# A change to a kernel

A Trainium2 kernel in raw Bass. Each change is traced through the code before it is run; then its result is given, and at the end why.

## The inputs

From the reference program:

~~~python
kernel_name = 'mk_adj_preln_d4_adj_r2_d3ea9e'
~~~

The reference program's inputs, by name, type and shape:

~~~text
x: float32 [8, 1024, 256]
adj: float32 [8, 1024, 1024]
L0_gnn_Wq_w: float32 [256, 256]
L0_gnn_Wq_b: float32 [256]
L0_gnn_Wk_w: float32 [256, 256]
L0_gnn_Wk_b: float32 [256]
L0_gnn_Wv_w: float32 [256, 256]
L0_gnn_Wv_b: float32 [256]
L1_gnn_w: float32 [256, 256]
L2_gnn_W: float32 [256, 512]
L3_gnn_Wv: float32 [256, 256]
L3_gnn_bv: float32 [256]
L3_gnn_aw: float32 [512, 1]
L3_gnn_ab: float32 [1]
L3_gnn_Wk: float32 [3, 256, 256]
L3_gnn_bk: float32 [3, 256]
~~~

## The kernel

This version passes the check below.

~~~python
from contextlib import ExitStack
import concourse.bass as bass
from concourse import mybir
F32 = mybir.dt.float32
F32R = mybir.dt.float32r
ALU = mybir.AluOpType
ACT = mybir.ActivationFunctionType
P = 128
B, N, D = 8, 1024, 256
NB = N // P
FB = D // P
CH = 512
BPC = CH // P
NT = NB * (N // CH)
NV = NT // 2
RW = D + 2
ACCS = 4
S_BANK = 4
HRING = 3
R3_RING = 3
RING = 3
LN_EPS, DEG_EPS, SUM_EPS = 1e-5, 1e-6, 1e-12
LNS = 4 * NB
RES = 5 * NB
ENDS = {0: BPC, BPC: BPC + 1, BPC + 1: NB}
DEN = NB + len(ENDS)
RDEN = 2 * len(ENDS) + 1
L0, L1, L2, L3A, L3B = (NB * k for k in range(5))
BLOCKS_PE = "O4 T0 O5 T1 J0 O6 T2 J1 T3 J2 O7 T4 J3 T5 J4 F0 T6 J5 F1 T7 J6 F2 J7 F3 F4 F5 F6 F7"
BLOCKS_ACT = "N0 H0 N1 N2 H1 R0 N3 H2 R1 N4 H3 R2 N5 H4 R3 N6 H5 R4 H6 R5 N7 H7 R6 R7"
BLOCKS_DVE = ("X0 S0 X1 S1 X2 S2 H0 X3 S3 H1 X4 S4 R0 H2 R1 X5 S5 H3 X6 S6 R2 H4 R3 X7 S7 H5 R4 H6 R5 "
              "H7 R6 R7 Q0")
WEIGHTS_PE = ("O4 T0 O5 T1 J0 O6 T2 J1 I0 T3 J2 T4 I1 O7 J3 I2 T5 I3 G0 J4 G1 T6 J5 I4 T7 J6 G2 I5 J7 "
              "G3 I6 G4 I7 G5 V0 G6 V1 V2 V3 G7 V4 V5 V6 V7")
WEIGHTS_ACT = ("N0 H0 N1 N2 H1 R0 N3 H2 R1 N4 H3 R2 N5 H4 R3 N6 C0 N7 H5 G0 R4 H6 E0 H7 G1 R5 R6 E1 W0 "
               "G2 R7 E2 C1 W1 G3 G4 E3 W2 G5 E4 W3 E5 W4 G6 E6 W5 G7 E7 W6 W7 K0 K1 K2 K3")
WEIGHTS_DVE = ("X0 S0 X1 S1 X2 S2 H0 X3 S3 H1 X4 S4 R0 H2 R1 X5 S5 H3 X6 S6 R2 H4 X7 S7 R3 L0 H5 R4 H6 "
               "L1 H7 P0 R5 R6 L2 P1 R7 L3 P2 L4 P3 L5 P4 L6 P5 L7 P6 D0 Y0 Y1 Y2 Y3 P7")
WEIGHTS_POOL = ("N0 N1 N2 N3 R0 N4 R1 N5 R2 N6 R3 N7 R4 R5 W0 R6 R7 W1 W2 W3 W4 W5 W6 W7 S0 S1 S2 S3 S4 "
                "K4 K5 K6 K7 S5 S6 S7 B0 B1")
TAIL_PE = "E0 E1 T4 E2 T5 E3 J4 T6 J5 T7 F4 J6 F5 J7 F6 F7"
TAIL_ACT = "N4 N5 H4 N6 H5 N7 R4 H6 R5 H7 R6 R7"
TAIL_DVE = "X4 S4 X5 X6 S5 X7 S6 S7 H4 H5 R4 H6 R5 H7 R6 R7"
FIRST_ACT = "N0 N1 N2 H0 H1 N3 H2 N4 H3 N5 H4 N6 H5 N7 H6 H7"
LAST_PE = "T0 T1 E0 E1 E2 T2 E3 T3 F4 T4 F5 T5 F6 T6 F7 T7 O4 t0 t1 O5 t2 O6 t3 O7"
LAST_ACT = "N0 N1 N2 H0 H1 K4 K5 K6 K7 N3 H2 N4 H3 N5 H4 N6 H5 N7 H6 H7 t0 t1 t2 t3"
LAST_DVE = ("S0 S1 S2 K0 K1 K2 K3 S3 S4 D4 Y4 D5 Y5 H0 Y6 Y7 H1 S5 H2 S6 H3 S7 H4 H5 H6 X0 H7 X1 X2 "
            "X3 X4 t0 t1 X5 t2 X6 t3 X7")
def gnn_program(nc, x_d, adjT_d, Wq_d, Wk_d, bq_d, bk_d, WvT_d, bv_d, w1_d, w2_d,
                wv3T_d, bv3_d, aw_d, ab_d, wk2_d, wk10_d, bk3_d, out_d):
    ctx = ExitStack()
    with ctx:
        def sb(name, shape, dt=F32):
            return ctx.enter_context(nc.sbuf_tensor(name, shape, dt))
        def sem(name):
            return ctx.enter_context(nc.semaphore(name))
        KB = 1024
        base = -(-nc.sbuf_base // 32) * 32
        sb("slab", [P, 108 * KB // 4])
        def at(name, shape, dt, off):
            return nc.alloc_sbuf_tensor_at(name, shape, dt, offset=base + off)
        a_hi = at("a_hi", [P, NB, N], F32R, 0)
        a_lo = at("a_lo", [P, NB, N], F32R, 32 * KB)
        a_work = at("a_work", [P, NB, N], F32, 32 * KB)
        t_hi = at("t_hi", [P, FB, N], F32R, 64 * KB)
        t_lo = at("t_lo", [P, FB, N], F32R, 72 * KB)
        terms = at("terms", [P, 7, BPC, D], F32, 64 * KB)
        G1, OWN = 0, 5
        si = at("si", [P, N], F32, 72 * KB)
        si2 = at("si2", [P, N], F32, 76 * KB)
        r3 = at("r3", [P, R3_RING, D + 2], F32, 80 * KB)
        p_hi = at("p_hi", [P, RING, CH], F32R, 80 * KB)
        p_lo = at("p_lo", [P, RING, CH], F32R, 86 * KB)
        p_work = at("p_work", [P, RING, CH], F32, 86 * KB)
        ht_hi = at("ht_hi", [P, FB, N], F32R, 92 * KB)
        ht_lo = at("ht_lo", [P, FB, N], F32R, 100 * KB)
        wq_raw = at("wq_raw", [P, FB, D], F32, 0)
        wk_raw = at("wk_raw", [P, FB, D], F32, 2 * KB)
        wv_raw = at("wv_raw", [P, FB, D], F32, 32 * KB)
        w1_raw = at("w1_raw", [P, FB, D], F32, 34 * KB)
        wv3_raw = at("wv3_raw", [P, FB, D], F32, 8 * KB)
        wk2_raw = at("wk2_raw", [P, FB, D], F32, 36 * KB)
        w2_raw = at("w2_raw", [P, FB, 2 * D], F32, 38 * KB)
        wk10_raw = at("wk10_raw", [P, FB, 2 * D], F32, 42 * KB)
        bk3_raw = at("bk3_raw", [P, 3, D], F32, 46 * KB)
        bq_raw = at("bq_raw", [P, FB], F32, 23 * KB)
        bk_raw = at("bk_raw", [P, FB], F32, 23 * KB + 32)
        bv3_raw = at("bv3_raw", [P, FB], F32, 23 * KB + 64)
        aw_raw = at("aw_raw", [P, 2, FB], F32, 23 * KB + 96)
        ab_raw = at("ab_raw", [P, 1], F32, 23 * KB + 128)
        bb = at("bb", [P, 2, FB], F32, 23 * KB + 160)
        aws = at("aws", [P, FB], F32, 23 * KB + 192)
        ones = at("ones", [P, P], F32, 24 * KB)
        sums = at("sums", [P, 2], F32, 25 * KB)
        bk_two = at("bk_two", [P, D], F32, 49 * KB)
        x_in = sb("x_in", [P, NB, D])
        x = sb("x", [P, NB, D])
        r_hi = [sb(f"r{k}_hi", [P, NB, RW], F32R) for k in range(2)]
        r_lo = [sb(f"r{k}_lo", [P, NB, RW], F32R) for k in range(2)]
        adj_in = sb("adj_in", [P, 2, 2, CH])
        wm = [sb(f"wm_{s}", [P, FB, D], F32R) for s in ("hi", "lo")]
        wv = [sb(f"wv_{s}", [P, FB, RW], F32R) for s in ("hi", "lo")]
        w1 = [sb(f"w1_{s}", [P, FB, D], F32R) for s in ("hi", "lo")]
        w2 = [sb(f"w2_{s}", [P, FB, 2 * D], F32R) for s in ("hi", "lo")]
        wk2 = [sb(f"wk2_{s}", [P, FB, RW], F32R) for s in ("hi", "lo")]
        wk10 = [sb(f"wk10_{s}", [P, FB, 2 * D], F32R) for s in ("hi", "lo")]
        bv_row = sb("bv_row", [P, D])
        bk_row = sb("bk_row", [P, D])
        h = sb("h", [P, HRING, D])
        u = sb("u", [P, 2, D])
        ident = sb("ident", [P, P])
        bn = sb("bn", [P, NB, 6])
        mv = sb("mv", [P, NB, 2])
        ve = sb("ve", [P, NB])
        rstd = sb("rstd", [P, NB])
        nmr = sb("nmr", [P, NB])
        minus_half = sb("minus_half", [P, 1])
        tc = sb("tc", [P, FB])
        g0 = sb("g0", [P, 1])
        s0 = sb("s0", [P, 1])
        g = sb("g", [P, NB])
        sj8 = sb("sj8", [P, NB])
        sj2 = sb("sj2", [P, NB])
        den = sb("den", [P, NB])
        rden = sb("rden", [P, NB])
        ps = ctx.enter_context(nc.psum_tensor("ps", [P, 8, CH], F32))
        passed_sp, passed_v, passed_p = sem("passed_sp"), sem("passed_v"), sem("passed_p")
        w_loaded, w_more_loaded = sem("w_loaded"), sem("w_more_loaded")
        x_loaded, stored = sem("x_loaded"), sem("stored")
        adj_loaded = [sem("adj_loaded0"), sem("adj_loaded1")]
        setup_v, setup_p, setup_a, setup_pe = sem("setup_v"), sem("setup_p"), sem("setup_a"), sem("setup_pe")
        bn_done, mv_done = sem("bn_done"), sem("mv_done")
        ve_done, rstd_done, nmr_done = sem("ve_done"), sem("rstd_done"), sem("nmr_done")
        xb_done = sem("xb_done")
        h_done, hthi_done = sem("h_done"), sem("hthi_done")
        tr_done = sem("tr_done")
        htlo_done = sem("htlo_done")
        pj_done, rhi_done, rlo_done = sem("pj_done"), sem("rhi_done"), sem("rlo_done")
        tp_done, thi_done, tlo_done = sem("tp_done"), sem("thi_done"), sem("tlo_done")
        s_done, exp_done, mul_done = sem("s_done"), sem("exp_done"), sem("mul_done")
        phi_done, plo_done, pv_done = sem("phi_done"), sem("plo_done"), sem("pv_done")
        ahi_done, alo_done = sem("ahi_done"), sem("alo_done")
        res_done, res_read = sem("res_done"), sem("res_read")
        den_done, rden_done, x2_done, out_done = sem("den_done"), sem("rden_done"), sem("x2_done"), sem("out_done")
        si_done, si_read = sem("si_done"), sem("si_read")
        leaky_done, e3_done = sem("leaky_done"), sem("e3_done")
        mul3_done, whi_done, wlo_done = sem("mul3_done"), sem("whi_done"), sem("wlo_done")
        r3_done, sj_done = sem("r3_done"), sem("sj_done")
        gh_done, g1_done, own_done = sem("gh_done"), sem("g1_done"), sem("own_done")
        ghi_done, glo_done, glo_late_done = sem("ghi_done"), sem("glo_done"), sem("glo_late_done")
        SETUP_BB = 2 + 2 + 1 + 3
        SETUP_T = SETUP_BB + (2 + 1 + 2) * FB
        SETUP_V = SETUP_T + 2 * FB + 4
        SETUP_P = 3 + 5 + 2
        WEIGHTS = ((wv, wv_raw), (w1, w1_raw), (w2, w2_raw), (wk2, wk2_raw), (wk10, wk10_raw))
        R_OF = {L0: 0, L1: 1, L2: 0, L3A: 1, L3B: 0}
        N_W, N_W_MORE = 8, 7
        def tr_bank(l, j):
            return 7 if j % 2 == 0 or (l == 1 and j < BPC) else 5
        def pj_bank(l, j):
            if l == 0:
                return (6, 7)[j % 2]
            return 6 if j % 2 == 0 or (l == 1 and j < BPC) else 4
        def last_use(bank, l, j):
            q = l * NB + j
            return next((p + 1 for p in range(q - 1, -1, -1) if bank(*divmod(p, NB)) == bank(l, j)), 0)
        T_BANKS = (7, 5, 7, 5)
        SI_BANKS = (0, 1)
        GH_BANKS = (2, 3, 7, 6, 5, 4, 7, 6)
        NEXT = 4
        def term(which, j):
            return terms[:, which + j // BPC, j % BPC]
        def bank_of(k):
            return slice(k.start % ACCS, k.start % ACCS + k.stop - k.start)
        def blk(j):
            return slice(j * P, (j + 1) * P)
        def pair(v):
            c, m = v // (NB // 2), v % (NB // 2) * 2
            return slice(m, m + 2), chunk(c)
        def chunk(c):
            return slice(c * CH, (c + 1) * CH)
        block = ctx.enter_context(nc.Block())
        @block.sync
        def _(sp):
            def halves(w):
                return w.rearrange("(a p) n -> p a n", p=P)
            def load_x(i):
                sp.dma_start(x_in[:], x_d[bass.ds(i, 1)].rearrange("b (j p) d -> p (b j) d", p=P)
                             if not isinstance(i, int) else
                             x_d[i].rearrange("(j p) d -> p j d", p=P)).then_inc(x_loaded, 16)
            def load_adj(i, s):
                c, pair_of = s % 8 // 4, s % 4
                src = adjT_d[i] if isinstance(i, int) else adjT_d[bass.ds(i, 1)]
                if isinstance(i, int):
                    src = src.rearrange("(a m p) n -> a p m n", m=2, p=P)[pair_of][:, :, chunk(c)]
                else:
                    src = src.rearrange("b (a m p) n -> a p (b m) n", m=2, p=P)[pair_of][:, :, chunk(c)]
                sp.dma_start(adj_in[:, s % 2], src).then_inc(adj_loaded[s % 2], 16)
            def freed(i, s):
                if s <= 9:
                    sp.wait_ge(mul_done, i * NT + 2 * (s - 1))
                    sp.sem_inc(passed_sp, 1)
                    sp.wait_ge(alo_done, i * NV + s - 1)
                else:
                    sp.wait_ge(mul3_done, i * NV + s - 9)
                sp.sem_inc(passed_sp, 1)
            def graph(i, more):
                for s in range(2, 8):
                    freed(i, s)
                    load_adj(i, s)
                sp.wait_ge(res_read, i * RES + L1)
                sp.sem_inc(passed_sp, 1)
                load_x(i + 1 if more else i)
                for s in range(8, 16):
                    freed(i, s)
                    load_adj(i, s)
                if more:
                    for s in range(16, 18):
                        freed(i, s)
                        load_adj(i + 1, s - 16)
            for dst, src in (
                (wk_raw[:], halves(Wk_d)), (wq_raw[:], halves(Wq_d)), (bq_raw[:], bq_d), (bk_raw[:], bk_d),
                (wv3_raw[:], halves(wv3T_d)), (bv3_raw[:], bv3_d), (aw_raw[:], aw_d),
                (ab_raw[:], ab_d.partition_broadcast(P)),
            ):
                sp.dma_start(dst, src).then_inc(w_loaded, 16)
            load_x(0)
            for k, (dst, src) in enumerate((
                (wv_raw[:], halves(WvT_d)), (bv_row[:], bv_d.partition_broadcast(P)),
                (w1_raw[:], halves(w1_d)), (w2_raw[:], halves(w2_d)), (wk2_raw[:], halves(wk2_d)),
                (wk10_raw[:], halves(wk10_d)), (bk3_raw[:], bk3_d.partition_broadcast(P)),
            )):
                sp.dma_start(dst, src).then_inc(w_more_loaded, 16)
                if k == 1:
                    for s in range(2):
                        load_adj(0, s)
            with sp.Fori(0, B - 1) as i:
                graph(i, True)
            graph(B - 1, False)
        @block.gpsimd
        def _(pool):
            gp = nc.gpsimd
            gp.memset(ident[:], 0.0).then_inc(setup_p, 1)
            gp.memset(minus_half[:], -0.5).then_inc(setup_p, 1)
            pool.wait_ge(setup_p, 2)
            gp.affine_select(out=ident[:], in_=ident[:], compare_op=ALU.not_equal, fill=1.0, base=0,
                             pattern=[[-1, P]], channel_multiplier=1).then_inc(setup_p, 1)
            def rstds(i, l, j):
                q = l * NB + j + 1
                pool.wait_ge(mv_done, i * LNS + q)
                pool.sem_inc(passed_p, 1)
                gp.tensor_scalar(ve[:, j:j + 1], mv[:, j, 1:2], LN_EPS, 1.0, ALU.add, ALU.mult).then_inc(ve_done, 1)
                pool.wait_ge(ve_done, i * LNS + q)
                gp.tensor_tensor(rstd[:, j:j + 1], ve[:, j:j + 1], minus_half[:], ALU.pow).then_inc(rstd_done, 1)
                pool.wait_ge(rstd_done, i * LNS + q)
                pool.sem_inc(passed_p, 1)
                gp.tensor_scalar(nmr[:, j:j + 1], mv[:, j, 0:1], rstd[:, j:j + 1], -1.0,
                                 ALU.mult, ALU.mult).then_inc(nmr_done, 1)
            def split_adj(i, v):
                mb, n = pair(v)
                pool.wait_ge(ahi_done, i * NV + v + 1)
                gp.tensor_tensor(a_lo[:, mb, n], adj_in[:, v % 2], a_hi[:, mb, n].bitcast(F32),
                                 ALU.subtract).then_inc(alo_done, 1)
            def w_split(i, v):
                mb, n = pair(v)
                pool.wait_ge(whi_done, i * NV + v + 1)
                gp.tensor_tensor(a_lo[:, mb, n], a_work[:, mb, n], a_hi[:, mb, n].bitcast(F32),
                                 ALU.subtract).then_inc(wlo_done, 1)
            def split_r(i, j):
                pool.wait_ge(rhi_done, i * LNS + 3 * NB + j + 1)
                gp.tensor_tensor(r_lo[1][:, j, 0:D], r3[:, j % R3_RING, 0:D], r_hi[1][:, j, 0:D].bitcast(F32),
                                 ALU.subtract).then_inc(rlo_done, 1)
            def own3(i, c):
                pool.wait_ge(g1_done, i * NB + (c + 1) * BPC)
                gp.tensor_tensor(terms[:, OWN + c], terms[:, OWN + c],
                                 bk_row[:].unsqueeze(1).broadcast_to([P, BPC, D]), ALU.add).then_inc(own_done, 1)
            def split_g(i, j):
                pool.wait_ge(ghi_done, i * NB + j + 1)
                gp.tensor_tensor(r_lo[0][:, j, 0:D], term(G1, j), r_hi[0][:, j, 0:D].bitcast(F32),
                                 ALU.subtract).then_inc(glo_late_done, 1)
            for j in range(NB):
                rstds(0, 0, j)
            steps = [3]
            def link(ins):
                steps[0] += 1
                ins.then_inc(setup_p, 1)
                pool.wait_ge(setup_p, steps[0])
            pool.wait_ge(w_more_loaded, 16 * N_W_MORE)
            for k, ((hi, lo), raw) in enumerate(WEIGHTS):
                width = raw.shape[2]
                pool.wait_ge(setup_a, k + 1)
                link(gp.tensor_tensor(lo[:, :, 0:width], raw[:], hi[:, :, 0:width].bitcast(F32), ALU.subtract))
            link(gp.tensor_tensor(bk_two[:], bk3_raw[:, 0], bk3_raw[:, 1], ALU.add))
            link(gp.tensor_tensor(bk_row[:], bk_two[:], bk3_raw[:, 2], ALU.add))
            assert steps[0] == SETUP_P
            with pool.Fori(0, B) as i:
                for v in range(NV):
                    split_adj(i, v)
                    for j in range(2 * v, min(2 * v + 2, NB)):
                        pool.wait_ge(h_done, i * LNS + j + 1)
                        gp.tensor_tensor(x_in[:, j], x_in[:, j], bv_row[:], ALU.add).then_inc(xb_done, 1)
                    for j in {4: (0, 1, 2), 5: (3,)}.get(v, ()):
                        rstds(i, 1, j)
                for j in range(BPC, NB):
                    rstds(i, 1, j)
                for j in range(NB):
                    rstds(i, 2, j)
                for what, j in WEIGHTS_POOL.split():
                    if what == "S":
                        rstds(i, NEXT, int(j))
                    else:
                        {"N": lambda i, j: rstds(i, 3, j), "R": split_r, "W": w_split, "B": own3,
                         "K": split_g}[what](i, int(j))
        @block.scalar
        def _(act):
            sc = nc.scalar
            def norm(i, l, j):
                q = l * NB + j + 1
                act.wait_ge(nmr_done, i * LNS + q)
                if q > HRING:
                    act.wait_ge(tr_done, i * LNS + q - HRING)
                src = x_in if l in (0, NEXT) else x
                sc.activation(h[:, (q - 1) % HRING], src[:, j], ACT.Relu, bias=nmr[:, j:j + 1],
                              scale=rstd[:, j:j + 1]).then_inc(h_done, 1)
            def ht(i, l, j):
                act.wait_ge(tr_done, i * LNS + l * NB + j + 1)
                sc.copy(ht_hi[:, :, blk(j)],
                        ps[:, tr_bank(l, j), 0:D].rearrange("p (a n) -> p a n", a=FB)).then_inc(hthi_done, 1)
            def right(i, l, j):
                k = l % 2
                act.wait_ge(pj_done, i * LNS + l * NB + j + 1)
                if l == 2:
                    sc.copy(term(OWN, j), ps[:, pj_bank(l, j), D:2 * D])
                if l == 3:
                    if j >= R3_RING:
                        act.wait_ge(rlo_done, i * LNS + l * NB + j - R3_RING + 1)
                        act.wait_ge(sj_done, i * NB + j - R3_RING + 1)
                        act.wait_ge(si_done, i * NB + j - R3_RING + 1)
                    sc.copy(r3[:, j % R3_RING], ps[:, pj_bank(l, j), 0:D + 2]).then_inc(r3_done, 1)
                sc.copy(r_hi[k][:, j, 0:D], ps[:, pj_bank(l, j), 0:D]).then_inc(rhi_done, 1)
            def adj_hi(i, v):
                mb, n = pair(v)
                act.wait_ge(adj_loaded[v % 2], i * 128 + 16 * (v // 2 + 1))
                sc.copy(a_hi[:, mb, n], adj_in[:, v % 2]).then_inc(ahi_done, 1)
            def t_split(i, l, v):
                db, c = v // 2, v % 2
                act.wait_ge(tp_done, i * 4 + l + v + 1)
                sc.activation(t_hi[:, db, chunk(c)], ps[:, T_BANKS[v]], ACT.Identity,
                              bias=tc[:, db:db + 1]).then_inc(thi_done, 1)
            def weighed(i, t):
                c, m = divmod(t, NB)
                if m == NB - 1:
                    act.wait_ge(res_done, i * RES + (c + 1) * BPC)
                else:
                    act.wait_ge(pv_done, i * (NT - 2) + t - c + 1)
            def expo(i, t):
                m = t % NB
                if t < NB:
                    act.wait_ge(rlo_done, i * LNS + t + 1)
                act.wait_ge(s_done, i * NT + t + 1)
                if t >= RING:
                    weighed(i, t - RING)
                sc.activation(p_work[:, t % RING], ps[:, S_BANK + t % 2], ACT.Exp,
                              bias=g[:, m:m + 1]).then_inc(exp_done, 1)
            def p_split(i, t):
                act.wait_ge(mul_done, i * NT + t + 1)
                sc.copy(p_hi[:, t % RING], p_work[:, t % RING]).then_inc(phi_done, 1)
            def si_copy(i, c):
                act.wait_ge(si_done, i * NB + (c + 1) * BPC)
                sc.copy(si[:, chunk(c)], ps[:, SI_BANKS[c]]).then_inc(si_read, 1)
                sc.mul(si2[:, chunk(c)], ps[:, SI_BANKS[c]], 0.2).then_inc(si_read, 1)
            def exp3(i, v):
                mb, n = pair(v)
                act.wait_ge(sj_done, i * NB + mb.stop)
                for m in range(mb.start, mb.stop):
                    act.wait_ge(leaky_done, i * NT + 2 * v + m - mb.start + 1)
                    sc.activation(a_work[:, m, n], a_work[:, m, n], ACT.Exp,
                                  bias=sj2[:, m:m + 1]).then_inc(e3_done, 1)
            def w_split(i, v):
                mb, n = pair(v)
                act.wait_ge(mul3_done, i * NV + v + 1)
                sc.copy(a_hi[:, mb, n], a_work[:, mb, n]).then_inc(whi_done, 1)
            def g1_copy(i, k):
                act.wait_ge(gh_done, i * NB + k + 1)
                sc.copy(terms[:, k // BPC:k // BPC + OWN + 1:OWN, k % BPC],
                        ps[:, GH_BANKS[k]].rearrange("p (a n) -> p a n", a=2)).then_inc(g1_done, 1)
            def g_split(i, j):
                act.wait_ge(res_read, i * RES + L3A + j + 1)
                sc.copy(r_hi[0][:, j, 0:D], term(G1, j)).then_inc(ghi_done, 1)
            AFTER = {9: [(norm, 0)], 10: [(norm, 1), (norm, 2)], 11: [(ht, 0)],
                     12: [(ht, 1), (right, 0), (norm, 3)], 13: [(ht, 2), (right, 1)],
                     14: [(ht, 3), (right, 2)], 15: [(right, 3)]}
            steps = {"N": norm, "H": ht, "R": right, "C": lambda i, l, c: si_copy(i, c),
                     "E": lambda i, l, v: exp3(i, v),
                     "W": lambda i, l, v: w_split(i, v), "G": lambda i, l, k: g1_copy(i, k),
                     "K": lambda i, l, j: g_split(i, j), "t": t_split}
            for what, j in FIRST_ACT.split():
                steps[what](0, 0, int(j))
            act.wait_ge(w_more_loaded, 16 * N_W_MORE)
            for (hi, lo), raw in WEIGHTS:
                sc.copy(hi[:, :, 0:raw.shape[2]], raw[:]).then_inc(setup_a, 1)
            act.wait_ge(setup_v, SETUP_T)
            for v in range(4):
                t_split(0, 0, v)
            act.wait_ge(setup_v, SETUP_V)
            with act.Fori(0, B) as i:
                right(i, 0, 0)
                right(i, 0, 1)
                expo(i, 0)
                adj_hi(i, 0)
                for t in range(NT):
                    if t + 1 < NT:
                        expo(i, t + 1)
                    if t == 0:
                        right(i, 0, 2)
                    p_split(i, t)
                    if t % 2 == 1 and t + 1 < NT:
                        adj_hi(i, (t + 1) // 2)
                    if t < 5:
                        right(i, 0, t + 3)
                    for what, j in AFTER.get(t, ()):
                        what(i, 1, j)
                for l, order in ((1, TAIL_ACT), (2, BLOCKS_ACT), (3, WEIGHTS_ACT)):
                    for what, j in order.split():
                        steps[what](i, l, int(j))
                for what, j in LAST_ACT.split():
                    steps[what](i, NEXT, int(j))
                for c in range(2):
                    act.wait_ge(out_done, i * NB + (c + 1) * BPC)
                    act.dma_start(out_d[bass.ds(i, 1)].rearrange("b (c j p) d -> c p (b j) d", c=2, p=P)[c],
                                  x[:, c * BPC:(c + 1) * BPC]).then_inc(stored, 16)
            act.wait_ge(stored, 16 + 32 * B)
        @block.vector
        def _(dve):
            ve_ = nc.vector
            steps = [0]
            def link(ins):
                steps[0] += 1
                ins.then_inc(setup_v, 1)
                dve.wait_ge(setup_v, steps[0])
            def split(w, dst, src):
                link(ve_.tensor_copy(dst(w[0]), src))
                link(ve_.tensor_tensor(dst(w[1]), src, dst(w[0]).bitcast(F32), ALU.subtract))
            for k in range(2):
                ve_.memset(r_hi[k][:, :, D:D + 1].bitcast(F32), 1.0)
                ve_.memset(r_hi[k][:, :, D + 1:RW].bitcast(F32), 0.0)
                link(ve_.memset(r_lo[k][:, :, D:RW].bitcast(F32), 0.0))
            for w in wv:
                link(ve_.memset(w[:, :, D:RW].bitcast(F32), 0.0))
            link(ve_.memset(ones[:], 1.0))
            def stats(i, l, j):
                q = l * NB + j + 1
                if l in (0, NEXT):
                    if j == 0:
                        dve.wait_ge(x_loaded, i * 16 + (16 if l == 0 else 32))
                elif l == 3:
                    dve.wait_ge(x2_done, i * NB + j + 1)
                else:
                    dve.wait_ge(res_read, i * RES + (l - 1) * NB + j + 1)
                src = x_in if l in (0, NEXT) else x
                ve_.bn_stats(bn[:, j], src[:, j]).then_inc(bn_done, 1)
                dve.wait_ge(bn_done, i * LNS + q)
                dve.sem_inc(passed_v, 1)
                ve_.bn_aggr(mv[:, j], bn[:, j]).then_inc(mv_done, 1)
            def ht(i, l, j):
                dve.wait_ge(hthi_done, i * LNS + l * NB + j + 1)
                ve_.tensor_tensor(ht_lo[:, :, blk(j)], ps[:, tr_bank(l, j), 0:D].rearrange("p (a n) -> p a n", a=FB),
                                  ht_hi[:, :, blk(j)].bitcast(F32), ALU.subtract).then_inc(htlo_done, 1)
            def right(i, l, j):
                k = l % 2
                dve.wait_ge(rhi_done, i * LNS + l * NB + j + 1)
                last = ps[:, pj_bank(l, j), D:D + 1]
                if l == 0:
                    ve_.tensor_scalar(g[:, j:j + 1], last, g0[:], None, ALU.add)
                ve_.tensor_tensor(r_lo[k][:, j, 0:D], ps[:, pj_bank(l, j), 0:D],
                                  r_hi[k][:, j, 0:D].bitcast(F32), ALU.subtract).then_inc(rlo_done, 1)
            def right3(i, j):
                dve.wait_ge(r3_done, i * NB + j + 1)
                last = r3[:, j % R3_RING, D:D + 1]
                ve_.tensor_scalar(sj8[:, j:j + 1], last, s0[:], 0.8, ALU.add, ALU.mult)
                ve_.tensor_scalar(sj2[:, j:j + 1], last, s0[:], 0.2, ALU.add, ALU.mult).then_inc(sj_done, 1)
            def res0(i, j):
                dve.wait_ge(res_done, i * RES + L0 + j + 1)
                if j in ENDS:
                    k, n = slice(j, ENDS[j]), list(ENDS).index(j)
                    dve.wait_ge(res_done, i * RES + L0 + k.stop)
                    ve_.reciprocal(rden[:, k], ps[:, bank_of(k), D]).then_inc(rden_done, 1)
                    dve.wait_ge(rden_done, i * RDEN + n + 1)
                if j == 0:
                    dve.wait_ge(stored, i * 32 + 16)
                dve.wait_ge(xb_done, i * NB + j + 1)
                ve_.scalar_tensor_tensor(out=x[:, j], in0=ps[:, j % ACCS, 0:D], scalar=rden[:, j:j + 1],
                                         in1=x_in[:, j], op0=ALU.mult, op1=ALU.add).then_inc(res_read, 1)
            def res1(i, j):
                dve.wait_ge(res_done, i * RES + L1 + j + 1)
                ve_.tensor_scalar(den[:, j:j + 1], ps[:, j % ACCS, D:D + 1], DEG_EPS, None,
                                  ALU.max).then_inc(den_done, 1)
                ve_.tensor_tensor(x[:, j], ps[:, j % ACCS, 0:D], x[:, j], ALU.add).then_inc(res_read, 1)
            def divide2(i, _):
                dve.wait_ge(den_done, i * DEN + NB)
                ve_.reciprocal(rden[:], den[:]).then_inc(rden_done, 1)
            def res2(i, j):
                dve.wait_ge(res_done, i * RES + L2 + j + 1)
                if j == 0:
                    dve.wait_ge(rden_done, i * RDEN + len(ENDS) + 1)
                ve_.scalar_tensor_tensor(out=u[:, j % 2], in0=ps[:, j % ACCS, 0:D], scalar=rden[:, j:j + 1],
                                         in1=term(OWN, j), op0=ALU.mult, op1=ALU.add).then_inc(res_read, 1)
                dve.wait_ge(res_read, i * RES + L2 + j + 1)
                ve_.scalar_tensor_tensor(out=x[:, j], in0=u[:, j % 2], scalar=0.0, in1=x[:, j],
                                         op0=ALU.max, op1=ALU.add).then_inc(x2_done, 1)
            def divide(i, j):
                k, n = slice(j, ENDS[j]), list(ENDS).index(j)
                dve.wait_ge(res_done, i * RES + L3A + k.stop)
                ve_.tensor_scalar(den[:, k], ps[:, bank_of(k), D], SUM_EPS, None, ALU.add).then_inc(den_done, 1)
                dve.wait_ge(den_done, i * DEN + NB + n + 1)
                ve_.reciprocal(rden[:, k], den[:, k]).then_inc(rden_done, 1)
                dve.wait_ge(rden_done, i * RDEN + len(ENDS) + 1 + n + 1)
            def res3a(i, j):
                ve_.scalar_tensor_tensor(out=term(G1, j), in0=ps[:, j % ACCS, 0:D], scalar=rden[:, j:j + 1],
                                         in1=term(G1, j), op0=ALU.mult, op1=ALU.add).then_inc(res_read, 1)
            def split_g(i, j):
                dve.wait_ge(ghi_done, i * NB + j + 1)
                ve_.tensor_tensor(r_lo[0][:, j, 0:D], term(G1, j), r_hi[0][:, j, 0:D].bitcast(F32),
                                  ALU.subtract).then_inc(glo_done, 1)
            def res3b(i, j):
                dve.wait_ge(res_done, i * RES + L3B + j + 1)
                dve.wait_ge(own_done, i * 2 + j // BPC + 1)
                ve_.scalar_tensor_tensor(out=u[:, j % 2], in0=ps[:, j % ACCS, 0:D], scalar=rden[:, j:j + 1],
                                         in1=term(OWN, j), op0=ALU.mult, op1=ALU.add).then_inc(res_read, 1)
                dve.wait_ge(res_read, i * RES + L3B + j + 1)
                ve_.scalar_tensor_tensor(out=x[:, j], in0=u[:, j % 2], scalar=0.0, in1=x[:, j],
                                         op0=ALU.max, op1=ALU.add).then_inc(out_done, 1)
            def adj_loads(i, s):
                dve.wait_ge(adj_loaded[s % 2], i * 128 + 16 * (s // 2 + 1))
            def product(i, t):
                c, m = divmod(t, NB)
                adj = adj_in[:, t // 2 % 2, t % 2]
                if t % 2 == 0:
                    adj_loads(i, t // 2)
                dve.wait_ge(exp_done, i * NT + t + 1)
                ve_.tensor_tensor(p_work[:, t % RING], p_work[:, t % RING], adj, ALU.mult).then_inc(mul_done, 1)
            def p_split(i, t):
                dve.wait_ge(phi_done, i * NT + t + 1)
                ve_.tensor_tensor(p_lo[:, t % RING], p_work[:, t % RING],
                                  p_hi[:, t % RING].bitcast(F32), ALU.subtract).then_inc(plo_done, 1)
            def product3(i, v):
                mb, n = pair(v)
                adj_loads(i, NV + v)
                dve.wait_ge(e3_done, i * NT + 2 * v + 2)
                ve_.tensor_tensor(a_work[:, mb, n], a_work[:, mb, n], adj_in[:, v % 2],
                                  ALU.mult).then_inc(mul3_done, 1)
            def leaky(i, v):
                mb, n = pair(v)
                dve.wait_ge(sj_done, i * NB + mb.stop)
                dve.wait_ge(si_read, i * 4 + (2 if v < NV // 2 else 4))
                for m in range(mb.start, mb.stop):
                    ve_.scalar_tensor_tensor(out=a_work[:, m, n], in0=si[:, n], scalar=sj8[:, m:m + 1],
                                             in1=si2[:, n], op0=ALU.add, op1=ALU.max).then_inc(leaky_done, 1)
            AFTER = {8: [(stats, 0)], 9: [(stats, 1), (stats, 2)], 10: [(stats, 3)], 11: [(ht, 0)],
                     12: [(ht, 1), (right, 0)], 13: [(ht, 2), (right, 1)], 14: [(ht, 3), (right, 2)],
                     15: [(right, 3)]}
            def t_split(i, l, v):
                db, c = v // 2, v % 2
                dve.wait_ge(thi_done, i * 4 + l + v + 1)
                ve_.scalar_tensor_tensor(out=t_lo[:, db, chunk(c)], in0=ps[:, T_BANKS[v]],
                                         scalar=tc[:, db:db + 1], in1=t_hi[:, db, chunk(c)].bitcast(F32),
                                         op0=ALU.add, op1=ALU.subtract).then_inc(tlo_done, 1)
            dve.wait_ge(w_loaded, 16 * N_W)
            link(ve_.tensor_tensor(bb[:, 0], bq_raw[:], bk_raw[:], ALU.mult))
            link(ve_.tensor_tensor(aws[:], aw_raw[:, 0], aw_raw[:, 1], ALU.add))
            link(ve_.tensor_tensor(bb[:, 1], bv3_raw[:], aws[:], ALU.mult))
            assert steps[0] == SETUP_BB
            for j in range(NB):
                stats(0, 0, j)
            dve.wait_ge(setup_pe, 1)
            for fb in range(FB):
                split(wm, lambda w: w[:, fb], ps[:, fb, 0:D])
                link(ve_.tensor_copy(tc[:, fb:fb + 1], ps[:, 2 + fb, 1:2]))
                ht(0, 0, 2 * fb)
                ht(0, 0, 2 * fb + 1)
            for fb in range(FB):
                split(wv, lambda w: w[:, fb, D:D + 1], ps[:, 2 + fb, 0:1])
            assert steps[0] == SETUP_T
            for j in range(4, NB):
                ht(0, 0, j)
            t_split(0, 0, 0)
            for fb in range(FB):
                split(wk2, lambda w: w[:, fb, D:D + 2], ps[:, 2 + fb, 2:4])
            t_split(0, 0, 1)
            link(ve_.tensor_copy(sums[:, 0:1], ps[:, 4, 0:1]))
            link(ve_.tensor_copy(sums[:, 1:2], ps[:, 4, 1:2]))
            link(ve_.tensor_copy(g0[:], sums[:, 0:1]))
            link(ve_.tensor_tensor(s0[:], sums[:, 1:2], ab_raw[:], ALU.add))
            assert steps[0] == SETUP_V
            t_split(0, 0, 2)
            t_split(0, 0, 3)
            ve_.memset(u[:, 0, 0:1], 0.0).then_inc(stored, 16)
            with dve.Fori(0, B) as i:
                right(i, 0, 0)
                right(i, 0, 1)
                product(i, 0)
                right(i, 0, 2)
                for t in range(NT):
                    if t + 1 < NT:
                        product(i, t + 1)
                    p_split(i, t)
                    if t < 5:
                        right(i, 0, t + 3)
                    if t == NB:
                        for j in range(BPC):
                            res0(i, j)
                    for what, j in AFTER.get(t, ()):
                        what(i, 1, j)
                for l, res, order in ((1, res0, TAIL_DVE), (2, res1, BLOCKS_DVE), (3, res2, WEIGHTS_DVE)):
                    steps = {"X": res, "S": lambda i, j: stats(i, l, j), "H": lambda i, j: ht(i, l, j),
                             "R": right3 if l == 3 else lambda i, j: right(i, l, j), "L": leaky, "P": product3, "Q": divide2, "D": divide, "Y": res3a}
                    for what, j in order.split():
                        steps[what](i, int(j))
                for what, j in LAST_DVE.split():
                    {"K": split_g, "D": divide, "Y": res3a, "X": res3b, "S": lambda i, j: stats(i, NEXT, j),
                     "H": lambda i, j: ht(i, NEXT, j), "t": lambda i, v: t_split(i, NEXT, v)}[what](i, int(j))
        @block.tensor
        def _(pe):
            mm = nc.tensor.matmul
            pe.wait_ge(w_loaded, 16 * N_W)
            pe.wait_ge(setup_v, SETUP_BB)
            for fb in range(FB):
                for ob in range(FB):
                    mm(ps[:, fb, 0:D], wk_raw[:, ob, blk(fb)], wq_raw[:, ob], start=ob == 0, stop=ob == 1)
                for w, vec, col in ((wk_raw, bq_raw[:].unsqueeze(1), 0), (wq_raw, bk_raw[:].unsqueeze(1), 1),
                                    (wv3_raw, aw_raw[:], 2)):
                    for ob in range(FB):
                        mm(ps[:, 2 + fb, col:col + vec.shape[1]], w[:, ob, blk(fb)], vec[:, :, ob],
                           start=ob == 0 and col == 0, stop=ob == 1, skip_group_check=True)
            pe.wait_ge(setup_p, 3)
            for ob in range(FB):
                last = mm(ps[:, 4, 0:2], ones[:], bb[:, :, ob], start=ob == 0, stop=ob == 1)
            last.then_inc(setup_pe, 1)
            def three(out, a_hi_, a_lo_, b_hi, b_lo, first, last):
                mm(out, a_hi_, b_hi, start=first, stop=False)
                mm(out, a_hi_, b_lo, start=False, stop=False)
                return mm(out, a_lo_, b_hi, start=False, stop=last)
            def tr(i, l, j):
                q = l * NB + j
                pe.wait_ge(h_done, i * LNS + q + 1)
                if last_use(tr_bank, l, j):
                    pe.wait_ge(htlo_done, i * LNS + last_use(tr_bank, l, j))
                for fb in range(FB):
                    last = nc.tensor.transpose(ps[:, tr_bank(l, j), blk(fb)], h[:, q % HRING, blk(fb)], ident[:])
                last.then_inc(tr_done, 1)
            def pj(i, l, j):
                q = l * NB + j
                w = (wv, w1, w2, wk2)[l]
                width = w[0].shape[2]
                pe.wait_ge(htlo_done, i * LNS + q + 1)
                if (l, j) == (0, 1):
                    pe.wait_ge(tlo_done, i * 4 + 3)
                if l == 3 and j >= 2:
                    pe.wait_ge(rhi_done, i * LNS + last_use(pj_bank, l, j))
                elif last_use(pj_bank, l, j):
                    pe.wait_ge(rlo_done, i * LNS + last_use(pj_bank, l, j))
                if l == 1 and j == 0:
                    pe.wait_ge(setup_v, SETUP_V)
                    pe.wait_ge(setup_p, SETUP_P)
                for fb in range(FB):
                    last = three(ps[:, pj_bank(l, j), 0:width], ht_hi[:, fb, blk(j)], ht_lo[:, fb, blk(j)],
                                 w[0][:, fb], w[1][:, fb], fb == 0, fb == FB - 1)
                last.then_inc(pj_done, 1)
            def agg(i, a, m, j, wait=None):
                k = R_OF[a]
                n = a + j
                if m == 0 and n >= ACCS and n - L3A not in range(ACCS):
                    pe.wait_ge(res_read, i * RES + n - ACCS + 1)
                width = D if a in (L2, L3B) else RW
                last = three(ps[:, j % ACCS, 0:width], a_hi[:, m, blk(j)], a_lo[:, m, blk(j)],
                             r_hi[k][:, m, 0:width], r_lo[k][:, m, 0:width], m == 0, m == NB - 1)
                if m == NB - 1:
                    last.then_inc(res_done, 1)
            def group(i, a, m):
                if a == L3B:
                    pe.wait_ge(glo_late_done, i * BPC + m - BPC + 1)
                else:
                    pe.wait_ge(rlo_done, i * LNS + a + m + 1)
                for j in range(BPC):
                    agg(i, a, m, j)
            def single(i, a, j):
                for m in range(NB):
                    agg(i, a, m, j)
            def score(i, t):
                c, m = divmod(t, NB)
                if t == 0:
                    pe.wait_ge(tlo_done, i * 4 + 4)
                if t >= 2:
                    pe.wait_ge(exp_done, i * NT + t - 1)
                for db in range(FB):
                    last = three(ps[:, S_BANK + t % 2], t_hi[:, db, blk(m)], t_lo[:, db, blk(m)],
                                 ht_hi[:, db, chunk(c)], ht_lo[:, db, chunk(c)], db == 0, db == FB - 1)
                last.then_inc(s_done, 1)
            def weigh(i, t):
                c, m = divmod(t, NB)
                pe.wait_ge(plo_done, i * NT + t + 1)
                if t < NB:
                    pe.wait_ge(rlo_done, i * LNS + t + 1)
                for j in range(BPC):
                    n = c * BPC + j
                    if m == 0 and n >= ACCS:
                        pe.wait_ge(res_read, i * RES + n - ACCS + 1)
                    last = three(ps[:, j, 0:RW], p_hi[:, t % RING, blk(j)], p_lo[:, t % RING, blk(j)],
                                 r_hi[0][:, m], r_lo[0][:, m], m == 0, m == NB - 1)
                    if m == NB - 1:
                        last.then_inc(res_done, 1)
                    elif j == BPC - 1:
                        last.then_inc(pv_done, 1)
            def run(i, l, a, order):
                f = {L0: L1, L1: L2, L3B: L3B}.get(a)
                for what, j in order.split():
                    j = int(j)
                    if what == "T":
                        tr(i, l, j)
                    elif what == "J":
                        pj(i, l, j)
                    elif what == "O":
                        single(i, a, j)
                    elif what == "F":
                        group(i, f, j)
                    elif what == "I":
                        si_row(i, j)
                    elif what == "G":
                        gh(i, j)
                    elif what == "t":
                        t_product(i, l, j)
                    elif what == "V":
                        weighed(i, j)
                    else:
                        early(i, f, j)
            def early(i, a, j):
                if j == 0:
                    if a == L3B:
                        pe.wait_ge(glo_done, i * BPC + BPC)
                    else:
                        pe.wait_ge(rlo_done, i * LNS + a + BPC)
                        pe.wait_ge(alo_done, i * NV + NV)
                for m in range(BPC):
                    agg(i, a, m, j)
            def t_product(i, l, v):
                db, c = v // 2, v % 2
                pe.wait_ge(htlo_done, i * LNS + l * NB + NB)
                if v >= 2:
                    pe.wait_ge(tlo_done, i * 4 + l + v - 1)
                for fb in range(FB):
                    last = three(ps[:, T_BANKS[v]], wm[0][:, fb, blk(db)], wm[1][:, fb, blk(db)],
                                 ht_hi[:, fb, chunk(c)], ht_lo[:, fb, chunk(c)], fb == 0, fb == FB - 1)
                last.then_inc(tp_done, 1)
            def si_row(i, j):
                c = j // BPC
                pe.wait_ge(r3_done, i * NB + j + 1)
                if j % BPC == 0:
                    pe.wait_ge(res_read, i * RES + L2 + BPC + SI_BANKS[c] + 1)
                nc.tensor.transpose(ps[:, SI_BANKS[c], blk(j % BPC)],
                                    r3[:, j % R3_RING, D + 1:D + 2].broadcast_to([P, P]),
                                    ident[:]).then_inc(si_done, 1)
            def gh(i, k):
                if k < 2:
                    pe.wait_ge(res_read, i * RES + L2 + BPC + GH_BANKS[k] + 1)
                elif k in (2, 4):
                    pe.wait_ge(htlo_done, i * LNS + LNS + k // 2 - 2)
                elif k in (3, 5):
                    pe.wait_ge(rhi_done, i * LNS + LNS + k // 2 - 2)
                else:
                    pe.wait_ge(g1_done, i * NB + k - 3)
                for fb in range(FB):
                    last = three(ps[:, GH_BANKS[k]], ht_hi[:, fb, blk(k)], ht_lo[:, fb, blk(k)],
                                 wk10[0][:, fb], wk10[1][:, fb], fb == 0, fb == FB - 1)
                last.then_inc(gh_done, 1)
            def weighed(i, v):
                c = v // (NB // 2)
                if v == 0:
                    pe.wait_ge(g1_done, i * NB + 2)
                    pe.wait_ge(si_read, i * 4 + 4)
                    pe.wait_ge(rlo_done, i * LNS + LNS)
                pe.wait_ge(wlo_done, i * NV + v + 1)
                for m in range(2 * v % NB, 2 * v % NB + 2):
                    for j in range(c * BPC, (c + 1) * BPC):
                        agg(i, L3A, m, j)
            AFTER = {10: [(tr, 0)], 11: [(tr, 1), (pj, 0)], 12: [(tr, 2), (pj, 1)],
                     13: [(tr, 3), (pj, 2)], 14: [(pj, 3)]}
            for j in range(NB):
                tr(0, 0, j)
            pe.wait_ge(setup_v, SETUP_T)
            for v in range(4):
                t_product(0, 0, v)
            pe.wait_ge(setup_p, 3 + 1)
            with pe.Fori(0, B) as i:
                pj(i, 0, 0)
                pj(i, 0, 1)
                score(i, 0)
                score(i, 1)
                pj(i, 0, 2)
                pj(i, 0, 3)
                for t in range(NT):
                    if t + 2 < NT:
                        score(i, t + 2)
                    if t < 4:
                        pj(i, 0, t + 4)
                    weigh(i, t)
                    for what, j in AFTER.get(t, ()):
                        what(i, 1, j)
                run(i, 1, L0, TAIL_PE)
                run(i, 2, L1, BLOCKS_PE)
                run(i, 3, L2, WEIGHTS_PE)
                pe.wait_ge(g1_done, i * NB + NB)
                pe.wait_ge(si_read, i * 4 + 4)
                run(i, NEXT, L3B, LAST_PE)
def kernel(x, adj, L0_gnn_Wq_w, L0_gnn_Wq_b, L0_gnn_Wk_w, L0_gnn_Wk_b, L0_gnn_Wv_w, L0_gnn_Wv_b,
           L1_gnn_w, L2_gnn_W, L3_gnn_Wv, L3_gnn_bv, L3_gnn_aw, L3_gnn_ab, L3_gnn_Wk, L3_gnn_bk):
    import numpy as np
    import concourse.bacc as bacc
    from concourse.bass_utils import run_bass_kernel_spmd
    def col(v):
        return np.asarray(v).reshape(-1, P).T
    def row(v):
        return np.asarray(v).reshape(1, -1)
    Wk, W2 = np.asarray(L3_gnn_Wk), np.asarray(L2_gnn_W)
    arrays = {
        "x": x,
        "adjT": np.asarray(adj).transpose(0, 2, 1),
        "wq": L0_gnn_Wq_w, "wk": L0_gnn_Wk_w,
        "bq": col(L0_gnn_Wq_b), "bk": col(L0_gnn_Wk_b),
        "wvT": np.asarray(L0_gnn_Wv_w).T, "bv": row(L0_gnn_Wv_b),
        "w1": L1_gnn_w,
        "w2": np.concatenate([W2[:, D:].T, W2[:, :D].T], axis=1),
        "wv3T": np.asarray(L3_gnn_Wv).T, "bv3": col(L3_gnn_bv),
        "aw": np.asarray(L3_gnn_aw).reshape(2, FB, P).transpose(2, 0, 1), "ab": row(L3_gnn_ab),
        "wk2": Wk[2], "wk10": np.concatenate([Wk[1], Wk[0]], axis=1),
        "bk3": L3_gnn_bk,
    }
    nc = bacc.Bacc("TRN2", target_bir_lowering=False, num_devices=1)
    arrays = {f"{n}_dram": np.ascontiguousarray(a) for n, a in arrays.items()}
    args = [nc.dram_tensor(n, a.shape, mybir.dt.from_np(a.dtype), kind="ExternalInput").ap()
            for n, a in arrays.items()]
    out = nc.dram_tensor("out_dram", (B, N, D), F32, kind="ExternalOutput").ap()
    gnn_program(nc, *args, out)
    r = run_bass_kernel_spmd(nc, [arrays], core_ids=[0])
    return r.results[0]["out_dram"]
~~~

## The check

Each version is built for the chip and then run in the instruction-level simulator with its race detector on. The run must end, and the outputs must be finite and agree with the reference within bounds. A version can fail by a data race, a semaphore race, a deadlock, NaN or inf, wrong values, a read of memory that it has not written, or a refusal by the build. The simulator fills memory that was never written with NaN and refuses most reads of bytes that still belong to an earlier tile. The race detector takes semaphore waits and drains, with what follows from them, as order. Queue order serves between TensorE's matmuls and transposes, except in the row-tile case below; on another engine it does not order a compute instruction's write after an earlier compute instruction's read, whatever the distance. It also counts as data races, when nothing orders them, two engines on one PSUM bank and 32-partition quadrant, reads included; two matmuls from different row tiles of one tiling mode into one bank and quadrant; and two Pool instructions in which different Q7 cores both read or both write the same 16 partitions, the cores being counted from each operand's start partition. A wait on an engine's compute instruction covers its earlier compute instructions. Most reads of SBUF or PSUM bytes last written under another tensor's name are refused, padding included.

## Change 1, to the kernel above

~~~diff
--- before.py
+++ after.py
@@ -256,11 +256,6 @@
                 pool.sem_inc(passed_p, 1)
                 gp.tensor_scalar(nmr[:, j:j + 1], mv[:, j, 0:1], rstd[:, j:j + 1], -1.0,
                                  ALU.mult, ALU.mult).then_inc(nmr_done, 1)
-            def split_adj(i, v):
-                mb, n = pair(v)
-                pool.wait_ge(ahi_done, i * NV + v + 1)
-                gp.tensor_tensor(a_lo[:, mb, n], adj_in[:, v % 2], a_hi[:, mb, n].bitcast(F32),
-                                 ALU.subtract).then_inc(alo_done, 1)
             def w_split(i, v):
                 mb, n = pair(v)
                 pool.wait_ge(whi_done, i * NV + v + 1)
@@ -295,7 +290,6 @@
             assert steps[0] == SETUP_P
             with pool.Fori(0, B) as i:
                 for v in range(NV):
-                    split_adj(i, v)
                     for j in range(2 * v, min(2 * v + 2, NB)):
                         pool.wait_ge(h_done, i * LNS + j + 1)
                         gp.tensor_tensor(x_in[:, j], x_in[:, j], bv_row[:], ALU.add).then_inc(xb_done, 1)
@@ -543,6 +537,11 @@
                 dve.wait_ge(phi_done, i * NT + t + 1)
                 ve_.tensor_tensor(p_lo[:, t % RING], p_work[:, t % RING],
                                   p_hi[:, t % RING].bitcast(F32), ALU.subtract).then_inc(plo_done, 1)
+            def split_adj(i, v):
+                mb, n = pair(v)
+                dve.wait_ge(ahi_done, i * NV + v + 1)
+                ve_.tensor_tensor(a_lo[:, mb, n], adj_in[:, v % 2], a_hi[:, mb, n].bitcast(F32),
+                                  ALU.subtract).then_inc(alo_done, 1)
             def product3(i, v):
                 mb, n = pair(v)
                 adj_loads(i, NV + v)
@@ -606,6 +605,8 @@
                     p_split(i, t)
                     if t < 5:
                         right(i, 0, t + 3)
+                    if t % 2 == 1:
+                        split_adj(i, t // 2)
                     if t == NB:
                         for j in range(BPC):
                             res0(i, j)
~~~

### Trace

1. The diff, in order.
 - Pool's `split_adj` is deleted. It read `adj_in` and `a_hi`, wrote `a_lo`, waited on `ahi_done` and incremented `alo_done`.
 - Its call at the head of each `for v in range(NV)` trip in Pool's Fori is deleted.
 - The same function is defined on Vector with the same operands, wait and increment.
 - Vector's `t` loop calls it at odd `t`, `v = t // 2`, after `p_split` and `right`, before `res0`.

2. Operands. The new Vector subtract has two SBUF inputs, `adj_in[:, v % 2]` and `a_hi[...]`, both starting at partition 0, so they share a quadrant. The output is F32R in SBUF, like Vector's existing `p_lo` split. No PSUM is involved.

3. Does the new position close a cycle? `split_adj(0)` at t=1 needs `ahi_done` 1, from ACT's `adj_hi(i, 0)` before its loop. At t=2v+1 it needs `ahi_done` v+1, and ACT issues `adj_hi(v)` after its own `p_split(2v-1)`. Vector's `product(2v)` at t=2v-1 needs load v. SP's `freed(i, v)` wants `mul_done` 2(v-1) and `alo_done` v-1, whose last part is `split_adj(v-2)` at t=2v-3. For v=2 that is t=1 and for v=7 it is t=11. Load 9 wants `alo_done` 8, given at t=15, before `product3`. No cycle appears.

4. Semaphore counts. `alo_done` now has one incrementer, Vector, with 8 per graph. `early(i, L1, 0)` waits for i*8+8, reached at t=15 before TAIL_PE needs it. The counts agree.

5. Is the later-graph overwrite of `a_lo` ordered after TensorE's L3B reads? ACT's `expo(i, 0)` waits `s_done` i*16+1, from a score matmul after those reads. `adj_hi` follows it, and its `ahi_done` is what Vector awaits. Matmuls complete in order by the Trainium skill's TensorE page, so those reads are covered. Pool's previous `w_split` writes are covered through `wlo_done` and TensorE.

6. Pool's remaining work. The `x_in` adds still wait `h_done` i*LNS+j+1, which covers the norm read, and through `mv_done` the statistics read. `rstds(i, 1, j)` comes after all eight such waits, so its overwrites of `nmr` and `rstd` are covered without `split_adj`.

7. First graph: who else uses the bytes of `a_lo`? It starts at 32 KiB with 4 KiB per `m` row. `split_adj(0, 0)` takes m=0,1 and columns 0:512, which is 32–34 KiB and 36–38 KiB. These are exactly `wv_raw` (32 KiB) and `wk2_raw` (36 KiB). v=1 takes 40–42 KiB and 44–46 KiB, inside `w2_raw` and `wk10_raw`. v=2 takes 48–50 KiB, over part of `bk3_raw` and all of `bk_two`.

8. Pool reads those in setup: `link(gp.tensor_tensor(lo[:, :, 0:width], raw[:], ...))` ends at `setup_p` 4 for `wv`, 5 for `w1`, 6 for `w2`, 7 for `wk2`, 8 for `wk10`. `bk_two` is written at 9 and read at 10. Formerly Pool itself wrote `a_lo` after waiting for 10.

9. Is Vector at t=1 ordered after `setup_p` 7? The candidate chains are:
 - Vector has no wait on `setup_p`.
 - TensorE waits `pe.wait_ge(setup_p, 3 + 1)` before its loop. This covers only the `wv_raw` read. Its `SETUP_P` wait sits in `pj(1, 0)`, reached after `weigh(i, 11)`.
 - ACT makes `setup_a` increments but never waits on `setup_p`; its own raw reads precede `adj_hi`.
 - SP's `freed` takes only `mul_done` and `alo_done`, both Vector's now.
 - Pool's `nmr_done` for layer 0 precedes the setup splits, so it says nothing of them.
 - `xb_done` comes after setup, but Vector first waits for it in `res0` at t=8.
 At t=1 nothing puts the Pool read of `wk2_raw` before Vector's write of 36–38 KiB. The same holds at t=3 for `w2_raw` and `wk10_raw`, and at t=5 for `bk3_raw` and `bk_two`.

10. Does the write of 32–34 KiB also lack order? The `setup_p` 4 wait precedes `score(0)`, whose `s_done` reaches ACT and then Vector by `ahi_done`. That part closes; the `wk2_raw` part does not.

11. Weighing. Counts, progress and steady-state reuse hold. The unordered pair in graph 0 exists whatever the timing: a Pool read of `wk2_raw` against a Vector write of `a_lo` over the same bytes. Pool may well finish in time and leave the values right, but elapsed time is not order for the detector. The forecast is a data race at `split_adj(0, 0)`.

Verdict before the run: it fails with a data race (chance of passing: 4 in 100).

### Result

The version failed with a data race.

~~~text
RaceCondition: Single-core race (core 0)
WRITE(a_lo_50) without proper synchronization with prior op READ(wk2_raw_68) which is Pool instruction #36, but this WRITE is only synchronized with Pool instructions through #33.
Prior Instruction I-407 :  PL TensorTensor wait:S[setup_a]>=4 out=[dt.float32r@wk2_lo_set:[[516, 128], [258, 2], [1, 256]]] in=[dt.float32@wk2_raw_68_set:[[512, 128], [1, 512]], dt.float32@wk2_hi_set:[[516, 128], [258, 2], [1, 256]]] op=AluOpType.subtract  update:S[setup_p]++1
Current Instruction I-1751 : DVE TensorTensor wait:S[ahi_done]>=R[DVE_tmp_1748] out=[dt.float32r@a_lo_50_set:[[8192, 128], [1024, 2], [1, 512]]] in=[dt.float32@adj_in_set:[[2048, 128], [1, 1024]], dt.float32@a_hi_49_set:[[8192, 128], [1024, 2], [1, 512]]] op=AluOpType.subtract  update:S[alo_done]++1
~~~

## Trying a fix

Step 9 found it: I-407 is Pool #36, the `wk2_raw` read at `setup_p` 7, while I-1751 is ordered only through #33. Vector needs a `setup_p` wait for `SETUP_P`; before its Fori, one wait covers the later reads of `w2_raw`, `wk10_raw`, `bk3_raw`, `bk_two`.

~~~diff
--- before.py
+++ after.py
@@ -595,4 +595,5 @@
             t_split(0, 0, 3)
             ve_.memset(u[:, 0, 0:1], 0.0).then_inc(stored, 16)
+            dve.wait_ge(setup_p, SETUP_P)
             with dve.Fori(0, B) as i:
                 right(i, 0, 0)
~~~

The wait orders every Pool setup read before any Vector write of `a_lo`. `SETUP_P` is 10, the last increment. The new risk is a cycle, but Pool's setup needs only loads, `mv_done` and `setup_a`, and the ACT work before `setup_a` needs only what Vector issues before this line. Later graphs are ordered through `ahi_done`. A second hidden race is the remaining doubt, and a small one. Chance of passing: 93 in 100.

The patched version passed the check.

The run confirms that no race is left under the check, which is not a run on a chip. The patch cures the fault and keeps the move. It orders more than the reported pair: Vector's loop now begins only after all of Pool's setup. By the code, raising TensorE's `3 + 1` to `SETUP_P` would also mend it, through `s_done` and `ahi_done`; that was not run. "needs only what Vector issues before this line": ACT also waits for `nmr_done`, `tr_done` and `w_more_loaded`, none of which needs anything after the new wait. Of the reads that the try calls later, that of `w2_raw` at `setup_p` 6 comes before that of `wk2_raw`; the wait for 10 covers it all the same.

## Why change 1 failed

By the check's text, a write to reused bytes needs a path of waits or drains after another engine's earlier read. Before the change Pool wrote `a_lo` itself, after its own `link` waits.

The hazard is real on a chip: the Trainium skill's architecture overview says that engines synchronize only through semaphores. If Pool ran late, `wk2_lo` would be computed from adjacency remainders; whether timing ever allows this was not run.

The trace in hindsight. The trace's forecast was right. Step 9 decided it by walking each engine's possible path and finding none; steps 7 and 8 supplied the byte overlap and the counts, and the message bears out the limit in step 10. One slip in step 9 changes nothing: `freed` also waits on `mul3_done` for `s` above 9, which is Vector's too. The further pairs at t=3 and t=5 are not named by the message, but the code supports them and the same added wait orders them. The pass of the patched version, which keeps the move, bears out steps 3 to 6 on progress, counts and later-graph reuse, for the check.

To carry over. When a write into aliased memory moves to another engine, list every earlier read and write of those bytes on the other engines, the old one included, and find a path of waits or drains from each of them to the new writer. The old engine's own waits do not move with the instruction.
